# A change to a kernel

A Trainium2 kernel in raw Bass. Each change is traced through the code before it is run; then its result is given, and at the end why.

## The inputs

The reference program's inputs, by name, type and shape:

~~~text
x: float32 [16, 128, 128]
ctx_1024: float32 [16, 77, 128]
mask_Bx1x1xS2_ik0: int32 [16, 1, 1, 77]
L0_xattn_Wq: float32 [128, 128]
L0_xattn_bq: float32 [128]
L0_xattn_Wk: float32 [128, 128]
L0_xattn_bk: float32 [128]
L0_xattn_Wv: float32 [128, 128]
L0_xattn_bv: float32 [128]
L0_xattn_Wo: float32 [128, 128]
L0_xattn_bo: float32 [128]
L0_ffn_centroids: float32 [8, 128]
L0_ffn_ln_g: float32 [8, 128]
L0_ffn_ln_b: float32 [8, 128]
L0_ffn_w1: float32 [8, 512, 128]
L0_ffn_b1: float32 [8, 512]
L0_ffn_w2: float32 [8, 128, 512]
L0_ffn_b2: float32 [8, 128]
L1_xattn_Wq: float32 [128, 128]
L1_xattn_Wk: float32 [128, 128]
L1_xattn_Wv: float32 [128, 128]
L1_xattn_gru_wih: float32 [384, 128]
L1_xattn_gru_whh: float32 [384, 128]
L1_xattn_gru_bih: float32 [384]
L1_xattn_gru_bhh: float32 [384]
L1_xattn_slot_norm_w: float32 [128]
L1_xattn_input_norm_w: float32 [128]
L1_ffn_Wg: float32 [128, 8]
L1_ffn_bg: float32 [8]
L1_ffn_W1: float32 [8, 128, 512]
L1_ffn_b1: float32 [8, 512]
L1_ffn_W2: float32 [8, 512, 128]
L1_ffn_b2: float32 [8, 128]
~~~

## The kernel

This version passes the check below. Parts that the changes do not touch are left out, as marked.

~~~python
from contextlib import ExitStack
import numpy as np
import concourse.bass as bass
from concourse import mybir
F32 = mybir.dt.float32
BF16 = mybir.dt.bfloat16
I32 = mybir.dt.int32
ALU = mybir.AluOpType
ACT = mybir.ActivationFunctionType
X = mybir.AxisListType.X
P = 128
B, S, D = 16, 128, 128
M = 77
H, HD = 16, 8
HV = HD + 1
E, F = 8, 512
FC = F // P
TILES = B * S // P + E - 1
# ... lines 19 to 22 left out
CHUNK_ROWS = [min(P, H * M - c * P) for c in range(CHUNKS)]
# ... lines 24 to 29 left out
C_IDENT, C_HEAD, C_TIE, C_JOTA = 0, 128, 144, 272
# ... lines 31 to 35 left out
W_ALL = 2 * F
EB = F + D
BIAS_ROWS = E * EB // P
GROUP = 4
# ... lines 40 to 46 stand in the diff
def need(eng, sem, count):
    if not (isinstance(count, int) and count <= 0):
        eng.wait_ge(sem, count)
def skewed(eng, first, main, last, step, unroll=2):
# ... lines 51 to 56 left out
    for t in range(hi, last + 1):
        step(t, t % 2)
def skewed_groups(eng, first, main, last, step):
    lo, hi = main
    for s in range(first, lo):
        step(s, s % NG)
    with eng.Fori(0, (hi - lo) // NG) as i:
        for k in range(NG):
            step(i * NG + (lo + k), (lo + k) % NG)
    for s in range(hi, last + 1):
        step(s, s % NG)
def build(nc, a, out):
    with ExitStack() as ctx:
        def sb(name, shape, dt=F32):
            return ctx.enter_context(nc.sbuf_tensor(name, shape, dt))
# ... lines 72 to 77 left out
        def sem(name):
            return ctx.enter_context(nc.semaphore(name))
        bank = [ctx.enter_context(nc.psum_tensor(f"bank{i}", [P, 512], F32)) for i in range(8)]
# ... lines 81 to 95 left out
        eps_ln = sb("eps_ln", [P, 1])
        hold = sb("hold", [1, 3])
        eps_rms = sb("eps_rms", [P, 1])
        ident = consts[:, C_IDENT:C_IDENT + P]
# ... lines 100 to 102 left out
        xh_all = sb("xh_all", [P, B, D])
        res_all = sb("res_all", [P, B, D])
        aff_all = sb("aff_all", [P, B, E])
# ... lines 106 to 110 left out
        onehot = sb("onehot", [P, B, E], BF16)
        tot = sb("tot", [P, E, B])
        cum = sb("cum", [P, E * B])
        n_pad = sb("n_pad", [P, E], I32)
        n_tile_i = sb("n_tile_i", [P, E], I32)
# ... lines 116 to 121 stand in the diff
        tile_cmp = sb("tile_cmp", [P, TILES, E])
        tile_e = sb("tile_e", [P, TILES])
        tile_tab = sb("tile_tab", [P, TILES], I32)
        share = sb("share", [P, B])
# ... lines 126 to 145 left out
        mask_i = xh_all[:].rearrange("p b d -> p (b d)")[:, 0:B * M].bitcast(I32)
        mask_f = res_all[:].rearrange("p b d -> p (b d)")[:, 0:B * M]
# ... lines 148 to 154 left out
        xnT = pair1("xnT", [P, S])
        qT = pair1("qT", [P, S])
# ... lines 157 to 160 left out
        pT = pair1("pT", [P, 4, S])
        rden = pair1("rden", [P, H])
        o_sb = pair1("o_sb", [P, D])
        oT = pair1("oT", [P, S])
# ... lines 165 to 174 left out
        xinT = pair1("xinT", [P, S])
        first.close()
        f_all = sb("f_all", [P, B, D])
        x2_all = sb("x2_all", [P, B, D])
        tile_rows = sb2("tile_rows", [P, TILES, D])
        xt, xtT, hid, hidT = ([sb2(f"{n}{i}", shape) for i in range(2)] for n, shape in (("xt", [P, D]), ("xtT", [P, P]), ("hid", [P, F]), ("hidT", [P, FC, P])))
# ... lines 181 to 190 stand in the diff
        rln = pair("rln", [P, G])
        hs = pair("hs", [P, G])
        cmax = pair("cmax", [M, GROUP])
        ex = pair("ex", [M, GROUP, S])
# ... lines 195 to 204 left out
        x3T = tr
        ld_const, ld_rows, ld_x, ld_ctx, ld_w1 = sem("ld_const"), sem("ld_rows"), sem("ld_x"), sem("ld_ctx"), sem("ld_w1")
        memset_ready = sem("memset_ready")
        mask_ready, neg_ready, kproj, kT_ready, kT_mask = (sem(n) for n in ("mask_ready", "neg_ready", "kproj", "kT_ready", "kT_mask"))
        small_ready, abproj, ab_ready = sem("small_ready"), sem("abproj"), sem("ab_ready")
        ctxsq_ready, ctxss_done, ctxln_ready, ctxr_ready, ctxn_ready, kq_done = (sem(n) for n in ("ctxsq_ready", "ctxss_done", "ctxln_ready", "ctxr_ready", "ctxn_ready", "kq_done"))
        v_done, v_ready, rows_cleared, ctxn_copied, vw_done, vw_ready, kq_ready = (
            sem(n) for n in ("v_done", "v_ready", "rows_cleared", "ctxn_copied", "vw_done", "vw_ready", "kq_ready"))
        lnx_st, lnx_mv, lnx_ln, lnx_r, xn_ready = (sem(n) for n in ("lnx_st", "lnx_mv", "lnx_ln", "lnx_r", "xn_ready"))
        xbo_ready, kblk_ready = sem("xbo_ready"), sem("kblk_ready")
        xnT_done, xnT_ready, q_done, q_ready = (sem(n) for n in ("xnT_done", "xnT_ready", "q_done", "q_ready"))
        s_done, max_ready, sub_ready, exp_ready = (sem(n) for n in ("s_done", "max_ready", "sub_ready", "exp_ready"))
        pT_done, pT_ready, pv_done = sem("pT_done"), sem("pT_ready"), sem("pv_done")
        rden_ready, o_ready, oT_done, oT_ready, wo_done = (sem(n) for n in ("rden_ready", "o_ready", "oT_done", "oT_ready", "wo_done"))
        x1_ready, st1_ready, mv1_ready, ln1_ready, r1_ready, xin_ready = (sem(n) for n in ("x1_ready", "st1_ready", "mv1_ready", "ln1_ready", "r1_ready", "xin_ready"))
        st2_ready, mv2_ready, ln2_ready, r2_ready, xh_ready = (sem(n) for n in ("st2_ready", "mv2_ready", "ln2_ready", "r2_ready", "xh_ready"))
        res_ready, xinT_done, xinT_ready, aff_done, aff_ready = (sem(n) for n in ("res_ready", "xinT_done", "xinT_ready", "aff_done", "aff_ready"))
        stored = sem("stored")
        v_placed = [sem(f"v_placed{q}") for q in range(NT)]
        consts2_ready, zeroed = sem("consts2_ready"), sem("zeroed")
        class Layer:
            def __init__(self, l):
                self.chain0, self.one0, self.tile0 = ROUTE_LINKS * l, l, TILES * l
                self.scatter0, self.gather0 = 16 * B * l, 16 * GROUP * l
        layers = [Layer(0), Layer(1)]
        (chain, onehot_ready, rank_done, total_done, pos_ready, tab_ready, share_in, share_exp, share_ready,
         scattered, xtT_done, xtT_ready, up_done, hid_ready, hidT_done, hidT_ready, down_done, y_ready) = (sem(n) for n in (
# ... lines 232 to 237 stand in the diff
        h0_ready, h_ready, sq_ready, ss_done, rln_ready, rs_ready, hs_ready = (
            sem(n) for n in ("h0_ready", "h_ready", "sq_ready", "ss_done", "rln_ready", "rs_ready", "hs_ready"))
        c_done, cmax_ready, csub_ready, cexp_ready, crec_ready, att_ready = (
            sem(n) for n in ("c_done", "cmax_ready", "csub_ready", "cexp_ready", "crec_ready", "att_ready"))
        asum_done, aln_ready, ar_ready, attn_ready, gh_done, gx_done = (sem(n) for n in ("asum_done", "aln_ready", "ar_ready", "attn_ready", "gh_done", "gx_done"))
        hnb_ready, tr_ready, tz_ready, u_ready, un_ready, nn_ready, dd_ready, e_ready = (
            sem(n) for n in ("hnb_ready", "tr_ready", "tz_ready", "u_ready", "un_ready", "nn_ready", "dd_ready", "e_ready"))
        hb_done, x3_chain, gmv3_ready, gln3_ready, gr3_ready, x3_ready, x3T_done, x3T_ready, logit_done, logit_ready = (
            sem(n) for n in ("hb_done", "x3_chain", "gmv3_ready", "gln3_ready", "gr3_ready", "x3_ready", "x3T_done", "x3T_ready", "logit_done", "logit_ready"))
        fin_chain, fin_ready = sem("fin_chain"), sem("fin_ready")
        def route_vector(dve, l):
            L = layers[l]
            count = [0]
            def link(ins):
                count[0] += 1
                ins.then_inc(chain, 1)
                dve.wait_ge(chain, L.chain0 + count[0])
            link(nc.vector.tensor_reduce(amax[:], aff_all[:], X, ALU.max))
            peak = amax[:].unsqueeze(2).broadcast_to([P, B, E])
            if l == 0:
                nc.vector.tensor_scalar(share[:], amax[:], -1.0, None, ALU.mult).then_inc(share_in, 1)
            else:
                nc.vector.tensor_tensor(eg[:], aff_all[:], peak, ALU.subtract).then_inc(share_in, 1)
            link(nc.vector.tensor_tensor(apick[:], aff_all[:], peak, ALU.is_ge))
            link(nc.vector.tensor_tensor(apick[:], apick[:], consts[:, C_TIE:C_TIE + B * E].rearrange("p (b e) -> p b e", e=E), ALU.mult))
            link(nc.vector.tensor_reduce(amax[:], apick[:], X, ALU.max))
            nc.vector.tensor_tensor(onehot[:], apick[:], peak, ALU.is_equal).then_inc(onehot_ready, 1)
# ... lines 265 to 288 stand in the diff
            else:
                link(nc.vector.tensor_reduce(share[:], eg[:], X, ALU.add))
            nc.vector.reciprocal(share[:], share[:]).then_inc(share_ready, 1)
            assert count[0] == ROUTE_LINKS
        def route_tensor(pe, l):
            L = layers[l]
            pe.wait_ge(onehot_ready, L.one0 + 1)
            flat = onehot[:].rearrange("p b e -> p (b e)")
            nc.tensor.matmul(bank[1][:, 0:B * E], ones_b[:], flat, start=True, stop=True).then_inc(total_done, 1)
            nc.tensor.matmul(bank[0][:, 0:B * E], upper[:], flat, start=True, stop=True).then_inc(rank_done, 1)
        def route_scalar(act, l):
            L = layers[l]
            act.wait_ge(share_in, L.one0 + 1)
            t = share if l == 0 else eg
            nc.scalar.activation(t[:], t[:], ACT.Exp).then_inc(share_exp, 1)
        def scatter(pool, l):
            L = layers[l]
            pool.wait_ge(pos_ready, L.one0 + 1)
            pool.wait_ge(zeroed, 32)
            for b in range(B):
                nc.gpsimd.indirect_dma_start(xs_dram[l], bass.IndirectOffsetOnAxis(pos[:, b:b + 1], 0), xh_all[:, b, :], None).then_inc(scattered, 16)
        def gather(pool, l):
            L = layers[l]
            pool.wait_ge(y_stored, 16 * len(STORES) * (l + 1))
            for b in range(B):
                nc.gpsimd.indirect_dma_start(f_all[:, b, :], None, ys_dram[l], bass.IndirectOffsetOnAxis(pos[:, b:b + 1], 0)).then_inc(gathered[b // GROUP], 16)
# ... lines 315 to 327 left out
        def experts_sync(sp, l):
            L = layers[l]
            sp.wait_ge(scattered, L.scatter0 + 16 * B)
            sp.dma_start(tile_rows[:, 0:EARLY, :], span(xs_dram[l], 0, EARLY)).then_inc(tiles_early, 16)
            sp.dma_start(tile_rows[:, EARLY:, :], span(xs_dram[l], EARLY, TILES)).then_inc(tiles_late, 16)
            for lo, hi in STORES:
                sp.wait_ge(y_ready, L.tile0 + hi)
# ... lines 335 to 337 left out
        def experts_tensor(pe, l):
            L = layers[l]
            def rows_turn(j, p):
                pe.wait_ge(xt_ready, L.tile0 + (j + 1))
                nc.tensor.transpose(bank[p][:, 0:P], xt[p][:], ident).then_inc(xtT_done, 1)
            def step(j, p):
                fixed = isinstance(j, int)
                if not fixed or j < TILES:
                    e = expert_of(pe, j)
                    pe.wait_ge(xtT_ready, L.tile0 + (j + 1))
# ... lines 348 to 352 left out
                if not fixed or j >= 1:
                    e = expert_of(pe, j - 1)
                    y = bank[6 + 1 - p][:, 0:D]
                    pe.wait_ge(hidT_ready, L.tile0 + j)
                    need(pe, y_ready, L.tile0 + (j - 2))
                    nc.tensor.matmul(y, ones3[:], bias3[:, bass.ds(e * EB + F, D)], start=True, stop=False)
                    for c in range(FC):
                        last = nc.tensor.matmul(y, hidT[1 - p][:, c, :],
                                                weights[:, bass.ds(e, 1), F + c * D:F + (c + 1) * D].rearrange("p o f -> p (o f)"),
                                                start=False, stop=c == FC - 1)
                    last.then_inc(down_done, 1)
                if not fixed or j < TILES:
                    pe.wait_ge(hid_ready, L.tile0 + (j + 1))
                    for c in range(FC):
                        last = nc.tensor.transpose(bank[4 + p][:, c * P:(c + 1) * P], hid[p][:, c * P:(c + 1) * P], ident)
                    last.then_inc(hidT_done, 1)
            pe.wait_ge(weights_loaded, 32 * (l + 1))
            pe.wait_ge(bias_loaded, 48 * (l + 1))
            rows_turn(0, 0)
            skewed(pe, 0, (2, 22), TILES, step, unroll=4)
        def experts_gpsimd(pool, l):
            L = layers[l]
            def step(j, p):
                need(pool, xtT_done, L.tile0 + (j - 1))
                src = tile_rows[:, bass.ds(j, 1), :].rearrange("p o d -> p (o d)")
                if l == 0:
                    e = expert_of(pool, j)
                    nc.gpsimd.tensor_tensor(xt[p][:], src, ln_gb[:, 0, bass.ds(e, 1), :].rearrange("p o d -> p (o d)"), ALU.mult).then_inc(xg_ready, 1)
                    pool.wait_ge(xg_ready, j + 1)
                    nc.gpsimd.tensor_tensor(xt[p][:], xt[p][:], ln_gb[:, 1, bass.ds(e, 1), :].rearrange("p o d -> p (o d)"), ALU.add).then_inc(xt_ready, 1)
                else:
                    nc.gpsimd.tensor_copy(xt[p][:], src).then_inc(xt_ready, 1)
            if l == 0:
                pool.wait_ge(ld_bias, 32)
            pool.wait_ge(tiles_early, 16 * (l + 1))
            skewed(pool, 0, (2, EARLY), EARLY - 1, step)
            pool.wait_ge(tiles_late, 16 * (l + 1))
            skewed(pool, EARLY, (EARLY, 22), TILES - 1, step)
        def experts_scalar(act, l):
            L = layers[l]
            def step(j, p):
                act.wait_ge(up_done, L.tile0 + (j + 1))
                nc.scalar.activation(hid[p][:], bank[2 + p][:], ACT.Silu if l else ACT.Relu).then_inc(hid_ready, 1)
            skewed(act, 0, (2, 22), TILES - 1, step, unroll=4)
        def experts_vector(dve, l):
            L = layers[l]
            def rows_turned(j, p):
                dve.wait_ge(xtT_done, L.tile0 + (j + 1))
                nc.vector.tensor_copy(xtT[p][:], bank[p][:, 0:P]).then_inc(xtT_ready, 1)
            def step(j, p):
# ... lines 403 to 405 left out
                if not fixed or j >= 1:
                    dve.wait_ge(down_done, L.tile0 + j)
                    nc.vector.tensor_copy(tile_rows[:, bass.ds(j - 1, 1), :].rearrange("p o d -> p (o d)"), bank[6 + 1 - p][:, 0:D]).then_inc(y_ready, 1)
                if not fixed or j < TILES:
                    dve.wait_ge(hidT_done, L.tile0 + (j + 1))
# ... lines 411 to 417 left out
        def _(sp):
# ... lines 419 to 432 left out
            for l in range(2):
                sp.dma_start(xs_dram[l].rearrange("(j p) d -> p j d", p=P), zero[:].unsqueeze(1).broadcast_to([P, TILES, D])).then_inc(zeroed, 16)
# ... lines 435 to 438 left out
            for g in range(NG):
                sp.wait_ge(fin_ready, g + 1)
                sp.dma_start(out[g * GROUP:(g + 1) * GROUP].rearrange("b s d -> s b d"), f_all[:, g * GROUP:(g + 1) * GROUP, :]).then_inc(stored, 16)
            sp.wait_ge(stored, 16 * NG)
# ... lines 443 to 504 left out
        def _(act):
# ... lines 506 to 517 left out
            def step(t, p):
                fixed = isinstance(t, int)
                before = not fixed or 0 <= t - 1 < B
                def turned(q):
# ... lines 522 to 524 left out
                    need(act, pv_done, n - 1)
                    rows_q = CHUNK_ROWS[hi - 1]
                    if rows_q < P:
                        nc.scalar.copy(pT[slot][0:rows_q, hi - 1 - lo, :], bank[3 + slot][0:rows_q, (hi - 1 - lo) * S:(hi - lo) * S])
                        hi -= 1
                    nc.scalar.copy(pT[slot][:, 0:hi - lo, :], bank[3 + slot][:, 0:(hi - lo) * S].rearrange("p (i s) -> p i s", s=S)).then_inc(pT_ready, 1)
                def exponents(g):
                    h0, n = HEAD_GROUPS[g]
                    act.wait_ge(sub_ready, 3 * t + g + 1)
                    nc.scalar.activation(probs[p][:, h0:h0 + n, :], probs[p][:, h0:h0 + n, :], ACT.Exp).then_inc(exp_ready, 1)
                if not fixed or 0 <= t + 1 < B:
                    act.wait_ge(xnT_done, t + 2)
                    nc.scalar.copy(xnT[1 - p][:], bank[6][:, 0:P]).then_inc(xnT_ready, 1)
                if before:
                    turned(0)
                if not fixed or 0 <= t - 4:
                    act.wait_ge(xinT_done, t - 3)
                    nc.scalar.copy(xinT[p][:], bank[7][:, 2 * P:3 * P]).then_inc(xinT_ready, 1)
# ... lines 543 to 546 left out
                if not fixed or 0 <= t - 4:
                    act.wait_ge(aff_done, t - 3)
                    nc.scalar.copy(aff_all[:, bass.ds(t - 4, 1), :].rearrange("p o e -> p (o e)"), bank[7][:, 3 * P:3 * P + E]).then_inc(aff_ready, 1)
                if not fixed or 0 <= t + 1 < B:
                    act.wait_ge(q_done, t + 2)
                    need(act, s_done, 3 * t)
                    nc.scalar.activation(qT[1 - p][:], bank[6][:, P:2 * P], ACT.Identity, scale=HD ** -0.5, bias=bq[:]).then_inc(q_ready, 1)
                if not fixed or 0 <= t < B:
                    exponents(1)
                if not fixed or 0 <= t - 2 < B:
                    act.wait_ge(oT_done, t - 1)
                    nc.scalar.copy(oT[p][:], bank[7][:, 0:P]).then_inc(oT_ready, 1)
# ... lines 559 to 569 left out
            for c in range(3):
                lo, hi = c * 512, min((c + 1) * 512, B * M)
                act.wait_ge(ctxss_done, c + 1)
                nc.scalar.activation(ctx_n[:, lo:hi], bank[5 + c][:, 0:hi - lo], ACT.Ln, scale=1.0 / D, bias=eps_rms[:]).then_inc(ctxln_ready, 1)
                act.wait_ge(ctxln_ready, c + 1)
                nc.scalar.activation(ctx_n[:, lo:hi], ctx_n[:, lo:hi], ACT.Exp, scale=-0.5).then_inc(ctxr_ready, 1)
            route_scalar(act, 0)
            def gru_inputs(b, p):
                act.wait_ge(vw_done, b + 1)
                nc.scalar.copy(vw_all[:, bass.ds(b, 1), :].rearrange("p o d -> p (o d)"), bank[2 + p][0:M, 0:GATES]).then_inc(vw_ready, 1)
            skewed(act, 0, (2, B), B - 1, gru_inputs)
# ... lines 581 to 589 stand in the diff
            def slot_step(s, g):
                fixed = isinstance(s, int)
                p = g % 2
                now = not fixed or s < SLOT_STEPS
                before = not fixed or 0 <= s - 1
                act.preload_act_table_set("natural_log_exp_and_others")
                if now:
                    act.wait_ge(ss_done, s + 1)
                    nc.scalar.activation(rln[p][:], bank[0][:], ACT.Ln, scale=1.0 / D, bias=eps_rms[:]).then_inc(rln_ready, 1)
                    act.wait_ge(rln_ready, s + 1)
                    nc.scalar.activation(rln[p][:], rln[p][:], ACT.Exp, scale=-0.5).then_inc(rs_ready, 1)
                if fixed and 2 <= s + 2 < NG:
                    group_rstd(s + 2, gmv_ready, gln_ready, gr_ready)
                if before:
                    act.wait_ge(asum_done, s)
                    nc.scalar.activation(aln[1 - p][:], bank[3][0:M, :], ACT.Ln).then_inc(aln_ready, 1)
                    act.wait_ge(aln_ready, s)
                    nc.scalar.activation(aln[1 - p][:], aln[1 - p][:], ACT.Exp, scale=-1.0).then_inc(ar_ready, 1)
                act.preload_act_table_set("exp_and_others")
                if before:
                    act.wait_ge(gx_done, 3 * s - 2)
                    nc.scalar.activation(tr[1 - p][:], bank[4][:], ACT.Tanh, scale=0.5, bias=brz[:, 0:1]).then_inc(tr_ready, 1)
                    act.wait_ge(gx_done, 3 * s - 1)
                    nc.scalar.activation(tz[1 - p][:], bank[5][:], ACT.Tanh, scale=0.5, bias=brz[:, 1:2]).then_inc(tz_ready, 1)
                if now:
                    act.wait_ge(csub_ready, s + 1)
                    nc.scalar.activation(ex[p][:], ex[p][:], ACT.Exp).then_inc(cexp_ready, 1)
                if before:
                    act.wait_ge(un_ready, s)
# ... lines 619 to 628 stand in the diff
        def _(dve):
            dve.wait_ge(ld_ctx, 16)
            nc.vector.tensor_scalar(mask_f, mask_i, 0.0, None, ALU.not_equal).then_inc(mask_ready, 1)
            dve.wait_ge(ld_const, 64)
            dve.wait_ge(ld_rows, 32)
            dve.wait_ge(mask_ready, 1)
            nc.vector.tensor_scalar(neg3[:], mask_f[0:3, :], 0.0, negp[:], ALU.is_equal, ALU.mult).then_inc(neg_ready, 1)
            nc.vector.tensor_scalar(bq[:], vecs[:, V_BQ:V_BQ + 1], HD ** -0.5, None, ALU.mult).then_inc(small_ready, 1)
            nc.vector.tensor_copy(upper[:], consts[:, C_UPPER:C_UPPER + P]).then_inc(consts2_ready, 1)
            nc.vector.tensor_tensor(brz[:], vecs[:, V_BIH:V_BIH + 2], vecs[:, V_BHH:V_BHH + 2], ALU.add).then_inc(consts2_ready, 1)
            nc.vector.tensor_scalar(bhn[:], vecs[:, V_BHH + 2:V_BHH + 3], 0.5, None, ALU.mult).then_inc(consts2_ready, 1)
            dve.wait_ge(consts2_ready, 3)
            nc.vector.tensor_scalar(brz[:], brz[:], 0.5, None, ALU.mult).then_inc(consts2_ready, 1)
            nc.vector.tensor_scalar(wslot[:], vecs[:, V_WSLOT:V_WSLOT + 1], D ** -0.5, None, ALU.mult).then_inc(small_ready, 1)
            for c in range(3):
                lo, hi = c * 512, min((c + 1) * 512, B * M)
                dve.wait_ge(kproj, c + 1)
                nc.vector.scalar_tensor_tensor(kT_all[:, lo:hi], bank[5 + c][:, 0:hi - lo], vecs[:, V_BK:V_BK + 1], mask_f[:, lo:hi],
                                               ALU.add, ALU.mult).then_inc(kT_ready, 1)
            def values(b, p):
# ... lines 649 to 651 left out
                nc.vector.tensor_tensor(
                    v_all[:, :, bass.ds(b, 1), 0:HD].rearrange("m h o c -> m (h o) c"),
                    bank[p][0:M, 0:D].rearrange("m (h c) -> m h c", c=HD),
                    rows[0:M, R_BV:R_BV + D].rearrange("m (h c) -> m h c", c=HD), ALU.add).then_inc(v_ready, 1)
# ... lines 656 to 658 left out
            def normalise(dst, src, mv_t, r_t, ready):
                nc.vector.tensor_scalar(dst, src, mv_t[:, 0:1], r_t[:], ALU.subtract, ALU.mult).then_inc(ready, 1)
            def row(t, b):
                return t[:, bass.ds(b, 1), :].rearrange("p o d -> p (o d)")
            def step(t, p):
                fixed = isinstance(t, int)
                if not fixed or t + 3 < B:
                    nc.vector.bn_stats(st[1 - p][:], row(x_all, t + 3)).then_inc(lnx_st, 1)
# ... lines 667 to 671 left out
                if not fixed or t + 3 < B:
                    dve.wait_ge(lnx_st, t + 4)
                    nc.vector.memset(hold[:, 0:1], 0.0)
                    nc.vector.bn_aggr(mv[1 - p][:], st[1 - p][:]).then_inc(lnx_mv, 1)
                if not fixed or 0 <= t - 2 < B:
                    dve.wait_ge(rden_ready, b + 1)
                    need(dve, oT_done, b - 1)
                    nc.vector.tensor_tensor(o_sb[p][:].rearrange("p (h c) -> p h c", c=HD), acc[:, :, 0:HD],
                                            rden[p][:].unsqueeze(2).broadcast_to([P, H, HD]), ALU.mult).then_inc(o_ready, 1)
                if not fixed or 0 <= t - 4:
                    dve.wait_ge(r2_ready, t - 3)
                    normalise(row(xh_all, t - 4), xin[p][:], mv2[p], rstd2[p], xh_ready)
                if not fixed or 0 <= t + 2 < B:
                    dve.wait_ge(lnx_r, t + 3)
                    need(dve, xnT_done, t + 1)
                    normalise(xn[p][:], row(x_all, t + 2), mv[p], rstd[p], xn_ready)
                if not fixed or 0 <= t < B:
# ... lines 689 to 691 left out
                    def largest(g):
                        src, top, _, n = scores(g)
                        dve.wait_ge(s_done, 3 * t + g + 1)
                        nc.vector.tensor_reduce(top, src, X, ALU.max).then_inc(max_ready, 1)
                    def less(g):
                        src, top, dst, n = scores(g)
                        dve.wait_ge(max_ready, 3 * t + g + 1)
                        need(dve, pT_done, NT * (t - 1))
                        nc.vector.tensor_tensor(dst, src, top.unsqueeze(2).broadcast_to([P, n, M]), ALU.subtract).then_inc(sub_ready, 1)
# ... lines 701 to 706 left out
                if not fixed or 0 <= t - 2 < B:
# ... lines 708 to 710 left out
                    need(dve, res_ready, b - 1)
                    nc.vector.tensor_tensor(x1[p][:], bank[7][:, P:2 * P], xbo[p][:], ALU.add).then_inc(x1_ready, 1)
# ... lines 713 to 715 left out
                if not fixed or 0 <= t - 2 < B:
                    dve.wait_ge(x1_ready, t - 1)
                    nc.vector.bn_stats(st1[p][:], x1[p][:]).then_inc(st1_ready, 1)
                if not fixed or 0 <= t - 3 < B:
                    dve.wait_ge(xin_ready, t - 2)
                    nc.vector.bn_stats(st2[1 - p][:], xin[1 - p][:]).then_inc(st2_ready, 1)
                if not fixed or 0 <= t - 2 < B:
                    dve.wait_ge(st1_ready, t - 1)
                    nc.vector.memset(hold[:, 1:2], 0.0)
                    nc.vector.bn_aggr(mv1[p][:], st1[p][:]).then_inc(mv1_ready, 1)
                if not fixed or 0 <= t - 3 < B:
                    dve.wait_ge(st2_ready, t - 2)
                    nc.vector.memset(hold[:, 2:3], 0.0)
                    nc.vector.bn_aggr(mv2[1 - p][:], st2[1 - p][:]).then_inc(mv2_ready, 1)
# ... lines 730 to 734 left out
            for k in range(3):
                nc.vector.tensor_copy(bias_part[:, :, k, :], left[:]).then_inc(bias_split, 1)
                if k < 2:
                    dve.wait_ge(bias_split, k + 1)
                    nc.vector.tensor_tensor(bias_left[:], left[:], bias_part[:, :, k, :], ALU.subtract).then_inc(bias_chain, 1)
# ... lines 740 to 742 left out
            nc.vector.tensor_scalar(ab[:, 0:D], bank[3][:, 0:D], vecs[:, V_WIN:V_WIN + 1], None, ALU.mult).then_inc(ab_ready, 1)
            nc.vector.tensor_scalar(ab[:, D:], bank[4][:, 0:GATES], vecs[:, V_WIN:V_WIN + 1], None, ALU.mult).then_inc(ab_ready, 1)
            dve.wait_ge(ctxr_ready, 3)
            nc.vector.tensor_tensor(ctx_n[:], ctx_n[:], ctxT_all[:], ALU.mult).then_inc(ctxn_ready, 1)
            dve.wait_ge(ctxn_ready, 1)
            def context_rows(b, p):
                need(dve, vw_done, b - 1)
# ... lines 750 to 752 left out
            for c in range(3):
                lo, hi = c * 512, min((c + 1) * 512, B * M)
                dve.wait_ge(kq_done, c + 1)
                nc.vector.tensor_scalar(kq_flat[:, lo:hi], bank[5 + c][:, 0:hi - lo], wslot[:], None, ALU.mult).then_inc(kq_ready, 1)
# ... lines 757 to 786 stand in the diff
            def slot_step(s, g):
                fixed = isinstance(s, int)
                p = g % 2
                now = not fixed or 0 <= s < SLOT_STEPS
                before = not fixed or 0 <= s - 1 < SLOT_STEPS
                g0 = (g - 1) % NG
                h0 = hT[:, g0 * G:(g0 + 1) * G]
                bring = s + 2 if fixed and 2 <= s + 2 < NG else None
                if now:
                    dve.wait_ge(rs_ready, s + 1)
                    nc.vector.tensor_tensor(hs[p][:], hT[:, g * G:(g + 1) * G], rln[p][:], ALU.mult).then_inc(hs_ready, 1)
                if bring:
                    rows_in(bring)
# ... lines 800 to 805 stand in the diff
                    dve.wait_ge(c_done, s + 1)
                    sc = bank[2][0:M, :].rearrange("m (b s) -> m b s", s=S)
                    nc.vector.tensor_reduce(cmax[p][:], sc, X, ALU.max).then_inc(cmax_ready, 1)
                    dve.wait_ge(cmax_ready, s + 1)
# ... lines 810 to 815 stand in the diff
                    nc.vector.scalar_tensor_tensor(u[1 - p][:], tr[1 - p][:], 1.0, hnb[1 - p][:], ALU.add, ALU.mult).then_inc(u_ready, 1)
                    dve.wait_ge(u_ready, s)
                    dve.wait_ge(gx_done, 3 * s)
                    nc.vector.tensor_tensor(u[1 - p][:], u[1 - p][:], bank[7][:], ALU.add).then_inc(un_ready, 1)
                if now:
                    dve.wait_ge(cexp_ready, s + 1)
                    nc.vector.tensor_reduce(csum[p][:], ex[p][:], X, ALU.add).then_inc(crec_ready, 1)
                    dve.wait_ge(crec_ready, 2 * s + 1)
                    nc.vector.reciprocal(crec[p][:], csum[p][:]).then_inc(crec_ready, 1)
# ... lines 825 to 830 stand in the diff
                    nc.vector.scalar_tensor_tensor(dd[1 - p][:], tz[1 - p][:], 1.0, dd[1 - p][:], ALU.add, ALU.mult).then_inc(e_ready, 1)
                    dve.wait_ge(e_ready, s)
                    nc.vector.scalar_tensor_tensor(h0, dd[1 - p][:], 0.5, nn[1 - p][:], ALU.mult, ALU.add).then_inc(h_ready, 1)
# ... lines 834 to 836 left out
            rows_scaled(0)
            rows_in(1)
            rows_scaled(1)
# ... lines 840 to 855 stand in the diff
            experts_vector(dve, 1)
            for g in range(NG):
# ... lines 858 to 866 stand in the diff
            for c in range(3):
                lo, hi = c * 512, min((c + 1) * 512, B * M)
                nc.tensor.matmul(bank[5 + c][:, 0:hi - lo], w0[:, 1, :], ctxT_all[:, lo:hi], start=True, stop=True).then_inc(kproj, 1)
            for b in range(B):
                need(pe, v_ready, b - 1)
# ... lines 872 to 876 left out
            def p_turn(b, par, q):
                n = b * NT + q
                lo, hi = TURNS[q]
                need(pe, pT_ready, n - 1)
                flat = probs[par][:].rearrange("p h m -> p (h m)")
                for c in range(lo, hi):
                    last = nc.tensor.transpose(bank[3 + (par + q) % 2][0:CHUNK_ROWS[c], (c - lo) * S:(c - lo + 1) * S], flat[:, c * P:c * P + CHUNK_ROWS[c]], ident)
                last.then_inc(pT_done, 1)
            def p_value(b, par, q):
                n = b * NT + q
                lo, hi = TURNS[q]
                if q == 0:
                    need(pe, o_ready, b)
# ... lines 890 to 893 left out
                for c in range(lo, hi):
                    own = CHUNK_PIECES[c]
                    h, count, rows_c = PIECES[own[0]][1], len(own), CHUNK_ROWS[c]
                    last = nc.tensor.matmul(bank[5][:, h * HV:(h + count) * HV].rearrange("p (h c) -> p h c", c=HV), pT[(par + q) % 2][0:rows_c, c - lo, :],
                                            v_rows[0:rows_c, own[0]:own[-1] + 1, bass.ds(b, 1), :].rearrange("p i o c -> p (i o) c"),
                                            start=False, stop=c == CHUNKS - 1)
                last.then_inc(pv_done, 1)
            def step(t, p):
# ... lines 902 to 907 left out
                def scores(g):
                    h0, n = HEAD_GROUPS[g]
                    need(pe, sub_ready, 3 * (t - 1) + g + 1)
                    dst = bank[g][:, 0:n * M]
                    nc.tensor.matmul(dst, qT[p][:], kblk[p][:, h0:h0 + n, :].rearrange("p h m -> p (h m)"), start=True, stop=False)
                    nc.tensor.matmul(dst.rearrange("p (h m) -> p h m", m=M), ones3[:], neg3[:, bass.ds(t * M, M)].unsqueeze(1).broadcast_to([3, n, M]),
# ... lines 914 to 918 left out
                if after:
                    pe.wait_ge(xn_ready, t + 2)
                    need(pe, q_ready, t + 1)
                    nc.tensor.transpose(bank[6][:, 0:P], xn[1 - p][:], ident).then_inc(xnT_done, 1)
# ... lines 923 to 945 left out
                if old:
# ... lines 947 to 950 left out
                    nc.tensor.transpose(bank[7][:, 0:P], o_sb[p][:], ident).then_inc(oT_done, 1)
# ... lines 952 to 971 left out
            def gru_inputs(b, p):
                pe.wait_ge(ctxn_copied, b + 1)
                need(pe, vw_ready, b - 1)
# ... lines 975 to 981 left out
            pe.wait_ge(pos_ready, 1)
            experts_tensor(pe, 0)
            pe.wait_ge(y_ready, TILES)
            def turn_in(g):
                pe.wait_ge(gx_ready, g + 1)
                need(pe, h0_ready, g)
                for i in range(GROUP):
                    last = nc.tensor.transpose(bank[1][:, i * P:(i + 1) * P], gx[g % 2][:, i, :], ident)
                last.then_inc(gT_done, 1)
            def slot_step(s, g):
                fixed = isinstance(s, int)
                p = g % 2
                now = not fixed or 0 <= s < SLOT_STEPS
                before = not fixed or 0 <= s - 1 < SLOT_STEPS
                g0 = (g - 1) % NG
                cols = lambda i: slice(i * S, (i + 1) * S)
                if now:
                    pe.wait_ge(sq_ready, s + 1)
                    need(pe, rln_ready, s)
                    nc.tensor.matmul(bank[0][:], ones_f[:], sq[p][:], start=True, stop=True).then_inc(ss_done, 1)
                if before:
                    h0 = hT[:, g0 * G:(g0 + 1) * G]
                    need(pe, hnb_ready, s - 1)
                    nc.tensor.matmul(bank[6][:], gru[:, 1, 2 * D:], h0, start=True, stop=True).then_inc(gh_done, 1)
                    pe.wait_ge(att_ready, s)
                    nc.tensor.matmul(bank[3][0:M, :], ones_f[0:M + 1, 0:M], att[1 - p][:], start=True, stop=True).then_inc(asum_done, 1)
# ... lines 1008 to 1013 stand in the diff
                    for i in range(GROUP):
                        last = nc.tensor.matmul(bank[2][0:M, cols(i)], kq_all[:, g * GROUP + i, :], hs[p][:, cols(i)], start=True, stop=True)
                    last.then_inc(c_done, 1)
                if before:
                    pe.wait_ge(attn_ready, s)
                    need(pe, un_ready, s - 1)
                    for k, bk in enumerate((4, 5, 7)):
                        for i in range(GROUP):
                            last = nc.tensor.matmul(bank[bk][:, cols(i)], vw_all[:, g0 * GROUP + i, k * D:(k + 1) * D], attn[1 - p][:, cols(i)],
                                                    start=bk == 7, stop=bk == 7 or i == GROUP - 1)
# ... lines 1024 to 1047 stand in the diff
            experts_tensor(pe, 1)
def _shape_constants():
    c = np.zeros((P, C_ALL), np.float32)
    c[:, C_IDENT:C_IDENT + P] = np.eye(P)
# ... lines 1052 to 1057 left out
def kernel(**inputs):
# ... lines 1059 to 1092 left out
    out = nc.dram_tensor("out", (B, S, D), F32, kind="ExternalOutput").ap()
# ... lines 1094 to 1096 left out
~~~

## The check

Each version is built for the chip and then run in the instruction-level simulator with its race detector on. The run must end, and the outputs must be finite and agree with the reference within bounds. A version can fail by a data race, a semaphore race, a deadlock, NaN or inf, wrong values, a read of memory that it has not written, or a refusal by the build. The simulator fills memory that was never written with NaN and refuses most reads of bytes that still belong to an earlier tile. The race detector takes semaphore waits and drains, with what follows from them, as order. Queue order serves between TensorE's matmuls and transposes, except in the row-tile case below; on another engine it does not order a compute instruction's write after an earlier compute instruction's read, whatever the distance. It also counts as data races, when nothing orders them, two engines on one PSUM bank and 32-partition quadrant, reads included; two matmuls from different row tiles of one tiling mode into one bank and quadrant; and two Pool instructions in which different Q7 cores both read or both write the same 16 partitions, the cores being counted from each operand's start partition. A wait on an engine's compute instruction covers its earlier compute instructions. Most reads of SBUF or PSUM bytes last written under another tensor's name are refused, padding included.

## Change 1, to the kernel above

~~~diff
--- before.py
+++ after.py
@@ -40,7 +40,7 @@
 G = GROUP * S
 NG = B // GROUP
 ITERS = 3
-ROUTE_LINKS = 20
+ROUTE_LINKS = 17
 SLOT_STEPS = ITERS * NG
 R_BV, R_BO, R_BG = 0, 128, 256
 R_ALL = 264
@@ -116,6 +116,7 @@
         n_tile = sb("n_tile", [P, E])
         tile_end = sb("tile_end", [P, E])
         base = sb("base", [P, E])
+        before_b = sb("before_b", [P, E * B])
         pos_be = sb("pos_be", [P, B, E])
         pos_f = sb("pos_f", [P, B])
         pos = sb("pos", [P, B], I32)
@@ -181,10 +182,10 @@
         second.close()
         xs_dram = [nc.dram_tensor(f"xs{l}", (TILES * P, D), F32, kind="Internal").ap() for l in range(2)]
         ys_dram = [nc.dram_tensor(f"ys{l}", (TILES * P, D), F32, kind="Internal").ap() for l in range(2)]
-        gst = sb("gst", [P, GROUP, 6])
-        gmv = sb("gmv", [P, GROUP, 2])
-        gln = sb("gln", [P, GROUP])
-        gr = sb("gr", [P, GROUP])
+        gst = sb("gst", [P, NG, GROUP, 6])
+        gmv = sb("gmv", [P, NG, GROUP, 2])
+        gln = sb("gln", [P, NG, GROUP])
+        gr = sb("gr", [P, NG, GROUP])
         gx = pair("gx", [P, GROUP, D])
         hT = sb("hT", [P, B * S])
         sq = pair("sq", [P, G])
@@ -232,6 +233,7 @@
              "chain", "onehot_ready", "rank_done", "total_done", "pos_ready", "tab_ready", "share_in", "share_exp", "share_ready",
              "scattered", "xtT_done", "xtT_ready", "up_done", "hid_ready", "hidT_done", "hidT_ready", "down_done", "y_ready"))
         tiles_early, tiles_late, xg_ready, xt_ready, y_stored, weights_loaded = sem("tiles_early"), sem("tiles_late"), sem("xg_ready"), sem("xt_ready"), sem("y_stored"), sem("weights_loaded")
+        before_ready = sem("before_ready")
         ld_bias, bias_split, bias_chain, bias_loaded = (sem(n) for n in ("ld_bias", "bias_split", "bias_chain", "bias_loaded"))
         gathered = [sem(f"gathered{g}") for g in range(NG)]
         x2_chain, gmv_ready, gln_ready, gr_ready, gx_ready, gT_done = (sem(n) for n in ("x2_chain", "gmv_ready", "gln_ready", "gr_ready", "gx_ready", "gT_done"))
@@ -265,24 +267,24 @@
             dve.wait_ge(total_done, L.one0 + 1)
             link(nc.vector.tensor_copy(tot[:], bank[1][:, 0:B * E].rearrange("p (b e) -> p e b", e=E)))
             link(nc.vector.tensor_tensor_scan(cum[:], consts[:, C_RESET:C_RESET + E * B], tot[:].rearrange("p e b -> p (e b)"), 0.0, ALU.mult, ALU.add))
-            cum_v = cum[:].rearrange("p (e b) -> p e b", b=B)
-            link(nc.vector.tensor_scalar(n_pad[:], cum_v[:, :, B - 1:B].rearrange("p e b -> p (e b)"), P - 1.0, None, ALU.add))
+            link(nc.vector.tensor_scalar(n_pad[:], cum[:].rearrange("p (e b) -> p e b", b=B)[:, :, B - 1:B].rearrange("p e b -> p (e b)"), P - 1.0, None, ALU.add))
+            nc.vector.tensor_tensor(before_b[:], cum[:], tot[:].rearrange("p e b -> p (e b)"), ALU.subtract).then_inc(before_ready, 1)
             link(nc.vector.tensor_scalar(n_tile_i[:], n_pad[:], 7, None, ALU.arith_shift_right))
+            dve.wait_ge(before_ready, L.one0 + 1)
+            dve.wait_ge(rank_done, L.one0 + 1)
+            nc.vector.tensor_tensor(pos_be[:], bank[0][:, 0:B * E].rearrange("p (b e) -> p b e", e=E), before_b[:].rearrange("p (e b) -> p b e", b=B),
+                                    ALU.add)
             link(nc.vector.tensor_copy(n_tile[:], n_tile_i[:]))
             link(nc.vector.tensor_tensor_scan(tile_end[:], ones_e[:], n_tile[:], 0.0, ALU.mult, ALU.add))
+            link(nc.vector.scalar_tensor_tensor(base[:], n_tile[:], -1.0, tile_end[:], ALU.mult, ALU.add))
+            link(nc.vector.scalar_tensor_tensor(pos_be[:], base[:].unsqueeze(1).broadcast_to([P, B, E]), float(P), pos_be[:], ALU.mult, ALU.add))
+            link(nc.vector.tensor_tensor(pos_be[:], pos_be[:], onehot[:], ALU.mult))
+            link(nc.vector.tensor_reduce(pos_f[:], pos_be[:], X, ALU.add))
+            nc.vector.tensor_copy(pos[:], pos_f[:]).then_inc(pos_ready, 1)
             link(nc.vector.tensor_tensor(tile_cmp[:], tile_end[:].unsqueeze(1).broadcast_to([P, TILES, E]),
                                          consts[:, C_JOTA:C_JOTA + TILES * E].rearrange("p (j e) -> p j e", e=E), ALU.is_le))
             link(nc.vector.tensor_reduce(tile_e[:], tile_cmp[:], X, ALU.add))
             nc.vector.tensor_scalar(tile_tab[:], tile_e[:], E - 1.0, None, ALU.min).then_inc(tab_ready, 1)
-            link(nc.vector.scalar_tensor_tensor(base[:], n_tile[:], -1.0, tile_end[:], ALU.mult, ALU.add))
-            link(nc.vector.tensor_scalar(base[:], base[:], float(P), None, ALU.mult))
-            link(nc.vector.tensor_tensor(cum[:], cum[:], tot[:].rearrange("p e b -> p (e b)"), ALU.subtract))
-            link(nc.vector.tensor_tensor(cum_v, cum_v, base[:].unsqueeze(2).broadcast_to([P, E, B]), ALU.add))
-            dve.wait_ge(rank_done, L.one0 + 1)
-            link(nc.vector.tensor_tensor(pos_be[:], bank[0][:, 0:B * E].rearrange("p (b e) -> p b e", e=E), cum[:].rearrange("p (e b) -> p b e", b=B), ALU.add))
-            link(nc.vector.tensor_tensor(pos_be[:], pos_be[:], onehot[:], ALU.mult))
-            link(nc.vector.tensor_reduce(pos_f[:], pos_be[:], X, ALU.add))
-            nc.vector.tensor_copy(pos[:], pos_f[:]).then_inc(pos_ready, 1)
             dve.wait_ge(share_exp, L.one0 + 1)
             if l == 0:
                 link(nc.vector.tensor_scalar(share[:], share[:], 1.0, None, ALU.add))
@@ -581,9 +583,9 @@
             experts_scalar(act, 0)
             def group_rstd(g, mv_sem, ln_sem, r_sem):
                 act.wait_ge(mv_sem, g + 1)
-                nc.scalar.activation(gln[:], gmv[:, :, 1:2].rearrange("p b o -> p (b o)"), ACT.Ln, bias=eps_ln[:]).then_inc(ln_sem, 1)
+                nc.scalar.activation(gln[:, g, :], gmv[:, g, :, 1:2].rearrange("p b o -> p (b o)"), ACT.Ln, bias=eps_ln[:]).then_inc(ln_sem, 1)
                 act.wait_ge(ln_sem, g + 1)
-                nc.scalar.activation(gr[:], gln[:], ACT.Exp, scale=-0.5).then_inc(r_sem, 1)
+                nc.scalar.activation(gr[:, g, :], gln[:, g, :], ACT.Exp, scale=-0.5).then_inc(r_sem, 1)
             act.preload_act_table_set("natural_log_exp_and_others")
             for g in range(2):
                 group_rstd(g, gmv_ready, gln_ready, gr_ready)
@@ -619,10 +621,14 @@
                     nc.scalar.activation(nn[1 - p][:], u[1 - p][:], ACT.Tanh, bias=vecs[:, V_BIH + 2:V_BIH + 3]).then_inc(nn_ready, 1)
             skewed_groups(act, 0, SLOT_MAIN, SLOT_STEPS, slot_step)
             act.preload_act_table_set("natural_log_exp_and_others")
+            for g in range(3):
+                group_rstd(g, gmv3_ready, gln3_ready, gr3_ready)
             for g in range(NG):
-                group_rstd(g, gmv3_ready, gln3_ready, gr3_ready)
                 act.wait_ge(x3T_done, g + 1)
-                nc.scalar.copy(x3T[g % 2][:], bank[4 + g][:]).then_inc(x3T_ready, 1)
+                need(act, logit_done, g - 1)
+                nc.scalar.copy(x3T[g % 2][:], bank[g][:]).then_inc(x3T_ready, 1)
+                if g == 0:
+                    group_rstd(3, gmv3_ready, gln3_ready, gr3_ready)
             route_scalar(act, 1)
             experts_scalar(act, 1)
         @block.vector
@@ -757,30 +763,39 @@
             experts_vector(dve, 0)
             def group_centre(g, src, chain, base_count, mv_sem, dst):
                 for i in range(GROUP):
-                    nc.vector.bn_stats(gst[:, i, :], src[:, i, :]).then_inc(chain, 1)
+                    nc.vector.bn_stats(gst[:, g, i, :], src[:, i, :]).then_inc(chain, 1)
                 dve.wait_ge(chain, base_count + GROUP)
                 for i in range(GROUP):
-                    last = nc.vector.bn_aggr(gmv[:, i, :], gst[:, i, :])
+                    last = nc.vector.bn_aggr(gmv[:, g, i, :], gst[:, g, i, :])
                 last.then_inc(mv_sem, 1)
                 dve.wait_ge(mv_sem, g + 1)
-                nc.vector.tensor_tensor(dst, src, gmv[:, :, 0:1].broadcast_to([P, GROUP, D]), ALU.subtract).then_inc(chain, 1)
+                nc.vector.tensor_tensor(dst, src, gmv[:, g, :, 0:1].broadcast_to([P, GROUP, D]), ALU.subtract).then_inc(chain, 1)
             def group_scale(g, chain, base_count, r_sem, dst, dst_sem):
                 dve.wait_ge(chain, base_count + GROUP + 1)
                 dve.wait_ge(r_sem, g + 1)
-                nc.vector.tensor_tensor(dst, dst, gr[:].unsqueeze(2).broadcast_to([P, GROUP, D]), ALU.mult).then_inc(dst_sem, 1)
-            XK = 2 + GROUP + 1
+                nc.vector.tensor_tensor(dst, dst, gr[:, g, :].unsqueeze(2).broadcast_to([P, GROUP, D]), ALU.mult).then_inc(dst_sem, 1)
+            XK = 1 + GROUP + 1
             def rows_in(g):
                 gb = slice(g * GROUP, (g + 1) * GROUP)
                 dve.wait_ge(gathered[g], 16 * GROUP)
                 dve.wait_ge(share_ready, 1)
-                nc.vector.tensor_tensor(f_all[:, gb, :], f_all[:, gb, :], share[:, gb].unsqueeze(2).broadcast_to([P, GROUP, D]), ALU.mult).then_inc(x2_chain, 1)
+                dve.wait_ge(res_ready, B)
+                for b in range(g * GROUP, (g + 1) * GROUP):
+                    last = nc.vector.scalar_tensor_tensor(x2_all[:, b, :], f_all[:, b, :], share[:, b:b + 1], res_all[:, b, :], ALU.mult, ALU.add)
+                last.then_inc(x2_chain, 1)
                 dve.wait_ge(x2_chain, XK * g + 1)
-                dve.wait_ge(res_ready, B)
-                nc.vector.tensor_tensor(x2_all[:, gb, :], f_all[:, gb, :], res_all[:, gb, :], ALU.add).then_inc(x2_chain, 1)
-                dve.wait_ge(x2_chain, XK * g + 2)
-                group_centre(g, x2_all[:, gb, :], x2_chain, XK * g + 2, gmv_ready, gx[g % 2][:])
+                group_centre(g, x2_all[:, gb, :], x2_chain, XK * g + 1, gmv_ready, gx[g % 2][:])
             def rows_scaled(g):
-                group_scale(g, x2_chain, XK * g + 2, gr_ready, gx[g % 2][:], gx_ready)
+                group_scale(g, x2_chain, XK * g + 1, gr_ready, gx[g % 2][:], gx_ready)
+            def rows_out(g):
+                gb = slice(g * GROUP, (g + 1) * GROUP)
+                dve.wait_ge(hb_done, g + 1)
+                nc.vector.tensor_tensor(x2_all[:, gb, :], x2_all[:, gb, :], bank[g][:].rearrange("p (b d) -> p b d", d=D), ALU.add).then_inc(x3_chain, 1)
+                dve.wait_ge(x3_chain, XK * g + 1)
+                group_centre(g, x2_all[:, gb, :], x3_chain, XK * g + 1, gmv3_ready, xh_all[:, gb, :])
+            def rows_scaled_out(g):
+                gb = slice(g * GROUP, (g + 1) * GROUP)
+                group_scale(g, x3_chain, XK * g + 1, gr3_ready, xh_all[:, gb, :], x3_ready)
             def first_slots(g):
                 dve.wait_ge(gT_done, g + 1)
                 nc.vector.tensor_copy(hT[:, g * G:(g + 1) * G], bank[1][:]).then_inc(h0_ready, 1)
@@ -800,6 +815,8 @@
                 if before:
                     dve.wait_ge(gh_done, s)
                     nc.vector.tensor_scalar(hnb[1 - p][:], bank[6][:], 0.5, bhn[:], ALU.mult, ALU.add).then_inc(hnb_ready, 1)
+                    if fixed and s == SLOT_STEPS:
+                        rows_out(0)
                     dve.wait_ge(ar_ready, s)
                     nc.vector.tensor_tensor(attn[1 - p][:], att[1 - p][0:M, :], aln[1 - p][:], ALU.mult).then_inc(attn_ready, 1)
                 if now:
@@ -810,6 +827,8 @@
                     nc.vector.tensor_tensor(ex[p][:], sc, cmax[p][:].unsqueeze(2).broadcast_to([M, GROUP, S]), ALU.subtract).then_inc(csub_ready, 1)
                 if bring:
                     rows_scaled(bring)
+                if fixed and s == SLOT_STEPS:
+                    rows_out(1)
                 if before:
                     dve.wait_ge(tr_ready, s)
                     dve.wait_ge(hnb_ready, s)
@@ -825,6 +844,8 @@
                     dve.wait_ge(crec_ready, 2 * s + 2)
                     nc.vector.tensor_tensor(att[p][0:M, :].rearrange("m (b s) -> m b s", s=S), ex[p][:], crec[p][:].unsqueeze(2).broadcast_to([M, GROUP, S]),
                                             ALU.mult).then_inc(att_ready, 1)
+                if fixed and s == SLOT_STEPS:
+                    rows_out(2)
                 if before:
                     dve.wait_ge(dd_ready, s)
                     dve.wait_ge(tz_ready, s)
@@ -840,16 +861,14 @@
             first_slots(0)
             first_slots(1)
             skewed_groups(dve, 0, SLOT_MAIN, SLOT_STEPS, slot_step)
+            rows_scaled_out(0)
+            rows_scaled_out(1)
+            rows_out(3)
+            rows_scaled_out(2)
+            rows_scaled_out(3)
             for g in range(NG):
-                gb = slice(g * GROUP, (g + 1) * GROUP)
-                K = 1 + GROUP + 1
-                dve.wait_ge(hb_done, g + 1)
-                nc.vector.tensor_tensor(x2_all[:, gb, :], x2_all[:, gb, :], bank[g][:].rearrange("p (b d) -> p b d", d=D), ALU.add).then_inc(x3_chain, 1)
-                dve.wait_ge(x3_chain, K * g + 1)
-                group_centre(g, x2_all[:, gb, :], x3_chain, K * g + 1, gmv3_ready, xh_all[:, gb, :])
-                group_scale(g, x3_chain, K * g + 1, gr3_ready, xh_all[:, gb, :], x3_ready)
                 dve.wait_ge(logit_done, g + 1)
-                nc.vector.tensor_tensor(aff_all[:, gb, :], bank[g][:, 0:GROUP * E].rearrange("p (b e) -> p b e", e=E),
+                nc.vector.tensor_tensor(aff_all[:, g * GROUP:(g + 1) * GROUP, :], bank[g][:, 0:GROUP * E].rearrange("p (b e) -> p b e", e=E),
                                         rows[:, R_BG:R_BG + E].unsqueeze(1).broadcast_to([P, GROUP, E]), ALU.add).then_inc(logit_ready, 1)
             dve.wait_ge(logit_ready, NG)
             route_vector(dve, 1)
@@ -858,9 +877,9 @@
                 gb = slice(g * GROUP, (g + 1) * GROUP)
                 dve.wait_ge(gathered[g], 2 * 16 * GROUP)
                 dve.wait_ge(share_ready, 2)
-                nc.vector.tensor_tensor(f_all[:, gb, :], f_all[:, gb, :], share[:, gb].unsqueeze(2).broadcast_to([P, GROUP, D]), ALU.mult).then_inc(fin_chain, 1)
-                dve.wait_ge(fin_chain, g + 1)
-                nc.vector.tensor_tensor(f_all[:, gb, :], f_all[:, gb, :], x2_all[:, gb, :], ALU.add).then_inc(fin_ready, 1)
+                for b in range(g * GROUP, (g + 1) * GROUP):
+                    last = nc.vector.scalar_tensor_tensor(f_all[:, b, :], f_all[:, b, :], share[:, b:b + 1], x2_all[:, b, :], ALU.mult, ALU.add)
+                last.then_inc(fin_ready, 1)
         @block.tensor
         def _(pe):
             pe.wait_ge(ld_const, 64)
@@ -1008,6 +1027,9 @@
                     need(pe, tz_ready, s - 1)
                     nc.tensor.matmul(bank[4][:], gru[:, 1, 0:D], h0, start=True, stop=False)
                     nc.tensor.matmul(bank[5][:], gru[:, 1, D:2 * D], h0, start=True, stop=False)
+                if fixed and s == SLOT_STEPS:
+                    for done in range(3):
+                        turn_back(done)
                 if now:
                     pe.wait_ge(hs_ready, s + 1)
                     need(pe, csub_ready, s)
@@ -1024,24 +1046,35 @@
                         last.then_inc(gx_done, 1)
                 if fixed and 2 <= s + 2 < NG:
                     turn_in(s + 2)
+            def turn_back(g):
+                pe.wait_ge(h_ready, SLOT_STEPS - NG + g + 1)
+                if g == 0:
+                    pe.wait_ge(csub_ready, SLOT_STEPS)
+                    pe.wait_ge(rln_ready, SLOT_STEPS)
+                if g == 3:
+                    pe.wait_ge(aln_ready, SLOT_STEPS)
+                for i in range(GROUP):
+                    last = nc.tensor.transpose(bank[g][:, i * P:(i + 1) * P], hT[:, (g * GROUP + i) * S:(g * GROUP + i + 1) * S], ident)
+                last.then_inc(hb_done, 1)
             turn_in(0)
             turn_in(1)
             skewed_groups(pe, 0, SLOT_MAIN, SLOT_STEPS, slot_step)
-            pe.wait_ge(csub_ready, SLOT_STEPS)
-            for g in range(NG):
-                pe.wait_ge(h_ready, SLOT_STEPS - NG + g + 1)
-                for i in range(GROUP):
-                    last = nc.tensor.transpose(bank[g][:, i * P:(i + 1) * P], hT[:, (g * GROUP + i) * S:(g * GROUP + i + 1) * S], ident)
-                last.then_inc(hb_done, 1)
-            for g in range(NG):
+            turn_back(3)
+            def rows_turn_out(g):
                 pe.wait_ge(x3_ready, g + 1)
                 for i in range(GROUP):
-                    last = nc.tensor.transpose(bank[4 + g][:, i * P:(i + 1) * P], xh_all[:, g * GROUP + i, :], ident)
+                    last = nc.tensor.transpose(bank[g][:, i * P:(i + 1) * P], xh_all[:, g * GROUP + i, :], ident)
                 last.then_inc(x3T_done, 1)
+            def logits(g):
                 pe.wait_ge(x3T_ready, g + 1)
                 for i in range(GROUP):
                     last = nc.tensor.matmul(bank[g][:, i * E:(i + 1) * E], x3T[g % 2][:, i * P:(i + 1) * P], gates[:, 1, :], start=True, stop=True)
                 last.then_inc(logit_done, 1)
+            rows_turn_out(0)
+            for g in range(NG):
+                if g + 1 < NG:
+                    rows_turn_out(g + 1)
+                logits(g)
             pe.wait_ge(logit_ready, NG)
             route_tensor(pe, 1)
             pe.wait_ge(pos_ready, 2)
~~~

### Trace

1. The hunks, in order.
   - `ROUTE_LINKS` goes from 20 to 17. New SBUF `before_b` [P, 128] and new semaphore `before_ready`.
   - `gst`, `gmv`, `gln`, `gr` gain a group dimension NG = 4.
   - `route_vector`: the position arithmetic is rebuilt and `pos` now precedes `tile_tab`. It touches `cum`, `tot`, `base`, `pos_be`, banks 0 and 1.
   - Scalar: `group_rstd` is indexed by g. The tail runs `group_rstd` 0..2 first and number 3 after the first copy; `x3T` is copied from `bank[g]` instead of `bank[4 + g]`.
   - Vector: `rows_in` is fused, XK is 6, and `rows_out`/`rows_scaled_out` are split. `rows_out(0..2)` sit inside slot step 12.
   - Vector: the final f_all step is fused and `fin_chain` is unused.
   - Tensor: `turn_back(0..2)` sit inside slot step 12; `rows_turn_out` and `logits` are skewed and use banks 0..3.

2. Link count. `amax`, is_ge, tie mult and max make 4; `tot`, `cum`, `n_pad`, `n_tile_i` reach 8; `n_tile`, `tile_end`, `base` reach 11; `pos_be` fused, `pos_be` masked, `pos_f` reach 14; `tile_cmp`, `tile_e` reach 16; the share link makes 17. Both layers have one share link, so the assert and `chain0 = 17*l` agree.

3. Is the unsignalled `pos_be` write visible to its reader? It carries no increment, but the next Vector instruction is `link(n_tile copy)`, whose wait on `chain` 9 covers earlier instructions. The fused read comes after chain 11. `before_b` is written after link 7, when `cum` and `tot` are complete, and `dve.wait_ge(before_ready, L.one0 + 1)` precedes its read. Bank 0 is read after `rank_done`. Only one input is in PSUM, as the Trainium skill's PSUM page demands of VectorE instructions.

4. Values. Old: rank + (cum - tot + 128*base), masked by onehot. New: before_b = cum - tot; pos_be = rank + before_b; then base*128 + pos_be; then masked. `before_b` is laid out (e b) and read as "p b e", matching bank 0. These are the same whole numbers.

5. `tile_tab` is now written after the `pos_ready` increment. Formerly a wait on `pos_ready` covered the table too. Does a table reader rest on it? `expert_of` and the waits on `tab_ready` are in left-out lines. The semaphore is incremented for the table and survives the change, but its waits are not printed. This remains an unresolved exposure, not a demonstrated fault. The Tensor wait `pe.wait_ge(pos_ready, 1)` still covers the bank 0 and bank 1 reads, which precede `pos`.

6. `rows_in` counts: four fused instructions, the last giving one increment, then 4 bn_stats and one subtract, 6 = XK. For g = 0 the waits are 1, 5, 6; for g = 3 they are 19, 23, 24. All increments are Vector's own and in order. The wait on the last fused instruction covers the three before it. `share[:, b:b + 1]` is a [P, 1] fp32 scalar, which VectorE accepts. `f_all` is no longer scaled in place; its next writer is layer 1's gather, behind `y_stored`, which follows later Vector `y_ready` increments.

7. Reused statistics slots. Phase three rewrites `gmv[:, g]` after Scalar read it: `rows_scaled` waited on `gr_ready`, which follows that read. Scalar rewrites `gln` and `gr` after `gmv3_ready`, a later Vector increment that covers Vector's old `gr` reads and, through `gr_ready`, Scalar's own old `gln` reads.

8. Slot step 12 has g = 0, p = 0, now false, before true, g0 = 3. It has to be a fixed step, since a looped step sets now true and so cannot be step 12. Tensor issues the bank 6 matmul, the bank 3 sum (att_ready 12, from Vector step 11), the bank 4 and 5 openings (tz_ready 11), then `turn_back(0..2)`.
   - `turn_back(0)` waits for h_ready 9, csub_ready 12, rln_ready 12. Bank 0's last reader is the Ln giving rln_ready 12; bank 2's last reader gives csub_ready 12.
   - `turn_back(1)` waits h_ready 10; bank 1's last reader, `first_slots(3)`, precedes that increment on Vector.
   - `turn_back(2)` waits h_ready 11, given by Vector step 11, which updates group 10 % 4 = 2 for its last time.
   - Groups 0..2 are final; step 12 writes only group 3 of `hT`.
   `turn_back` is defined before `skewed_groups` is called, so the closure resolves.

9. Can Vector's new waits close a cycle? Vector step 12: `hnb`, then `rows_out(0)` on hb_done 1, which needs only the step 11 values above. Scalar meanwhile takes asum_done 12 and gives ar_ready 12. Vector then gives attn_ready 12 and waits hb_done 2, already issued ahead of Tensor's attn wait. Tensor gives gx_done 34..36, Scalar gives tr and tz, Vector gives `un_ready`, then takes hb_done 3. Neither `rows_out(0)` nor its siblings wait on Scalar. No cycle appears in the printed order.

10. The added PSUM readers: during `rows_out(0..2)` Vector reads banks 0..2 while Scalar reads 3, 4, 5 and Tensor writes 4, 5, 7. Each bank is distinct per engine, and `hb_done` precedes each Vector read. `turn_back(3)` waits aln_ready 12, the last reader of bank 3, and h_ready 12.

11. Tail. x3_chain counts: `rows_out(g)` ends at 6g + 6 and `rows_scaled_out(g)` waits for 6g + 6. Vector order: scale 0, scale 1, out 3, scale 2, scale 3. Scalar gives gr3 1..3 once `rows_out(2)` is done, then copy 0 needs x3T_done 1, from x3_ready 1, already available. `group_rstd(3)` needs gmv3_ready 4, from `rows_out(3)`, whose hb_done 4 depends on nothing in this tail. Scale 3 then gets gr3_ready 4. Tensor runs turn 0, turn 1, logits 0, turn 2, logits 1, turn 3, logits 2, logits 3; turn 2 waits x3_ready 3, reachable. No deadlock.

12. Bank reuse there: `rows_turn_out(g)` overwrites bank g after x3_ready g + 1, behind `rows_out(g)`'s read. Scalar reads bank g while Tensor writes bank g + 1. `logits(g)` writes bank g after x3T_ready g + 1; Vector reads after logit_done g + 1. `x3T[g % 2]` is rewritten for g = 2 after logit_done 1 and for g = 3 after 2. Its first writes follow Vector's last `tr` reads through x3_ready and x3T_done.

13. `xh_all` is written earlier, in step 12. Its layer 0 scatter reads finished before `tiles_early`, and so before the layer 0 gather that Vector waited on. The final fused write to `f_all` waits `gathered` and `share_ready` 2; `fin_ready` on the fourth covers the first three.

14. Space grows about 1 KiB per partition (288 + 96 + 48 + 48 + 512 bytes); the total cannot be formed. Roughly 150 named semaphores are against the 256 on the core, of which some are reserved.

15. Weighing: no printed line yields a fault. The riskiest new access is Tensor's transposes into banks 0 and 2 at step 12, closed by `pe.wait_ge(rln_ready, SLOT_STEPS)` and `pe.wait_ge(csub_ready, SLOT_STEPS)`. The remaining doubt is a table reader relying on `pos_ready`, which would be a data race. The forecast is a pass.

Verdict before the run: it passes the check (chance of passing: 83 in 100).

### Result

The version failed with a data race.

~~~text
RaceCondition: Single-core race (core 0)
READ(tile_tab) without proper synchronization with prior op WRITE(tile_tab) which is DVE instruction #757, but this READ is only synchronized with DVE instructions through #754.
Prior Instruction I-2912 : DVE TensorScalarPtr wait:S[chain]>=33 out=[dt.int32@tile_tab_set:[[23, 128], [1, 23]]] in=[dt.float32@tile_e_set:[[23, 128], [1, 23]], 7] op0=AluOpType.min reverse0=False op1=AluOpType.bypass reverse1=False apply_transpose=False is_tensor_scalar_addr=False is_scalar_tensor_tensor=False is_tensor_tensor_scan=False negate_second_output=False  update:S[tab_ready]++1
Current Instruction I-4822 :  PE TensorLoad out=[R[PE_tmp_load_tile_tab_4821]] in=[dt.int32@tile_tab_set:[[23, 1], [1, 1]]] 
~~~

## Trying a fix

Step 5 found this: PE load I-4822 reads `tile_tab` in layer 1, ordered through DVE #754 (`pos`), while the write is #757 (`chain` 33 = 17 + 16). `experts_tensor` must wait for `tab_ready`; layer 0 of `experts_gpsimd`, the other printed table user, gets that wait too.

~~~diff
--- before.py
+++ after.py
@@ -369,4 +369,5 @@
                         last = nc.tensor.transpose(bank[4 + p][:, c * P:(c + 1) * P], hid[p][:, c * P:(c + 1) * P], ident)
                     last.then_inc(hidT_done, 1)
+            pe.wait_ge(tab_ready, L.one0 + 1)
             pe.wait_ge(weights_loaded, 32 * (l + 1))
             pe.wait_ge(bias_loaded, 48 * (l + 1))
@@ -386,4 +387,5 @@
                     nc.gpsimd.tensor_copy(xt[p][:], src).then_inc(xt_ready, 1)
             if l == 0:
+                pool.wait_ge(tab_ready, L.one0 + 1)
                 pool.wait_ge(ld_bias, 32)
             pool.wait_ge(tiles_early, 16 * (l + 1))
~~~

`tab_ready` rises once per layer on the table write itself, so counts 1 and 2 order every printed table use after it. That write waits only for Vector's chain, not for the experts, so no cycle arises. The second increment is ordered after the first through Vector's chain waits. No space or link count changes. A left-out reader, or a fault in the tail hidden until now, is the remaining risk; a pass is likely. Chance of passing: 88 in 100.

The patched version passed the check.

The run confirms that ordering the experts behind `tab_ready` removes the reported race; the patched version was not run on a chip. The Tensor hunk cures the fault and gives up no part of the change. The Pool hunk, not tested alone, rests on a guess that the left-out `expert_of` reads the table. "waits only for Vector's chain" is false: Vector also waits for `total_done`, `rank_done` and `before_ready` ahead of that write.

## Why change 1 failed

The check states that a wait on an engine's compute instruction covers its earlier compute instructions; such a wait gives no order over later ones. In the kernel before the change `tile_tab` was written before `pos`, so `pe.wait_ge(pos_ready, 2)` covered the table. The change writes `tile_tab` after `pos`, and no other wait ordered Tensor's read after that write.

The Trainium skill's architecture page calls unsynchronized access to one memory a real hazard. A stale read would pick layer 0's experts. The DMA round trips before `xt_ready` make it improbable; chip behaviour is not run.

The trace in hindsight. Step 5 found the right place, but stopped at the missing body of `expert_of` and called the matter "an unresolved exposure, not a demonstrated fault". It also wrote that the waits on `tab_ready` "are in left-out lines", as if such waits were known to exist; the message shows that none orders Tensor's read.

The printed code spoke against that. `expert_of(pe, j)` takes no layer, so it has no evident way to form layer 1's count, `L.one0 + 1`. Between `pe.wait_ge(pos_ready, 2)` and the first `expert_of` call the printed waits are `weights_loaded`, `bias_loaded` and `xt_ready`; `xtT_ready` comes after that call. Step 5's remark that the `pos_ready` wait covers Vector's reads of banks 0 and 1 is true, but the moved table write lies outside that wait.

Step 15 repeated the doubt, named the data race correctly, yet forecast a pass. It also ranked the transposes into banks 0 and 2 as the riskiest new access, although their waits close them and the table read had no printed wait. Step 10's "Each bank is distinct per engine" is false by its own list, in which Scalar reads banks 4 and 5 and Tensor writes them; what keeps those two apart is Scalar's waits on `gx_done` and Tensor's on `tz_ready`. The link count of 17, the `x2_chain` values and the 992 added bytes recount correctly.

To carry over. When a change moves a compute instruction's write past the increment that consumers wait on, follow each consumer from that wait to its first read and find a wait on the write or on a later compute instruction or drain of its engine, made by the consumer itself or by another engine that the consumer in turn waits for. An increment alone protects nothing: the waits before the read have to lead back to the write.
